# A change to a kernel

A Trainium2 kernel in raw Bass. Each change is traced through the code before it is run; then its result is given, and at the end why.

## The inputs

The reference program's inputs, by name, type and shape:

~~~text
x: float32 [4, 512, 128]
ctx_1024: float32 [4, 77, 128]
condB_tau: float32 [4]
fside_BxS2_0: float32 [4, 77]
condB_pt: float32 [4]
_lenS2: int32 [4]
L0_xcond_Wq: float32 [128, 128]
L0_xcond_bq: float32 [128]
L0_xcond_Wk: float32 [128, 128]
L0_xcond_bk: float32 [128]
L0_xcond_Wv: float32 [128, 128]
L0_xcond_bv: float32 [128]
L0_xcond_Wo: float32 [128, 128]
L0_xcond_bo: float32 [128]
L0_ffn_ln_gamma: float32 [128]
L0_ffn_ln_beta: float32 [128]
L0_ffn_Wr: float32 [8, 128]
L0_ffn_W12: float32 [8, 1024, 128]
L0_ffn_W3: float32 [8, 128, 512]
L1_xcond_Wq: float32 [128, 128]
L1_xcond_bq: float32 [128]
L1_xcond_Wk: float32 [128, 128]
L1_xcond_bk: float32 [128]
L1_xcond_Wv: float32 [128, 128]
L1_xcond_bv: float32 [128]
L1_xcond_Wo: float32 [128, 128]
L1_xcond_bo: float32 [128]
L1_ffn_w1: float32 [512, 128]
L1_ffn_conv_w: float32 [512, 1, 3]
L1_ffn_conv_b: float32 [512]
L1_ffn_w2: float32 [128, 512]
L2_xcond_W_a: float32 [128, 128]
L2_xcond_W_c: float32 [128, 256]
L2_ffn_Wqkv: float32 [6, 128, 3072]
L2_ffn_q_scale: float32 [6, 64]
L2_ffn_k_scale: float32 [6, 64]
L2_ffn_Wo: float32 [6, 1024, 128]
L2_ffn_ln_g: float32 [6, 128]
L2_ffn_ln_b: float32 [6, 128]
L2_ffn_W1: float32 [6, 128, 682]
L2_ffn_b1: float32 [6, 682]
L2_ffn_W2: float32 [6, 341, 128]
L2_ffn_b2: float32 [6, 128]
L3_xcond_Wq: float32 [128, 128]
L3_xcond_bq: float32 [128]
L3_xcond_Wk: float32 [128, 128]
L3_xcond_bk: float32 [128]
L3_xcond_Wv: float32 [128, 128]
L3_xcond_bv: float32 [128]
L3_xcond_Wo: float32 [128, 128]
L3_xcond_bo: float32 [128]
L3_ffn_Wg: float32 [8, 128]
L3_ffn_W1: float32 [8, 128, 512]
L3_ffn_b1: float32 [8, 512]
L3_ffn_W2: float32 [8, 512, 128]
L3_ffn_b2: float32 [8, 128]
~~~

## The kernel

This version passes the check below. Parts that the changes do not touch are left out, as marked.

~~~python
from contextlib import ExitStack
from itertools import chain
import numpy as np
import concourse.bass as bass
from concourse import mybir
F32 = mybir.dt.float32
BF16 = mybir.dt.bfloat16
I32 = mybir.dt.int32
U32 = mybir.dt.uint32
ALU = mybir.AluOpType
ACT = mybir.ActivationFunctionType
AX = mybir.AxisListType
B, S, D, L = 4, 512, 128, 77
NT = B * S // 128
H = 16
E = 8
DEPTH = 6
# ... lines 18 to 28 left out
def view(ap, pat, **k):
    return ap.rearrange(pat, **k)
# ... lines 31 to 46 left out
        self.K, self.base = K, {}
# ... lines 48 to 52 left out
    def at(self, event, n):
        return self.K.s[event], self.base[event] + n
# ... lines 55 to 57 left out
        self.mem = ctx.enter_context(nc.sbuf_tensor("mem", [128, self.words_in_all], F32))
        self.ps = ctx.enter_context(nc.psum_tensor("ps", [128, 8, 512], F32))
        self.at = 0
    def words(self, n):
        a = self.at
        self.at += n
        assert self.at <= self.words_in_all, self.at
        return self.mem[:, a:a + n]
# ... lines 66 to 71 left out
        self.nc, self.d, self.kept, self.slots, self.out = nc, d, kept, slots, out
        self.s, self.counted = Semaphores(nc, ctx), {}
        self.m = m = Memory(nc, ctx)
        self.ps = m.ps
        self.v, self.a, self.p = (Steps(self.s[n]) for n in ("vector_step", "scalar_step", "gpsimd_step"))
        words, tile3, tile4 = m.words, m.tile3, m.tile4
# ... lines 78 to 81 left out
        self.onesf = words(128)
# ... lines 83 to 122 left out
        words = self.m.words
# ... lines 124 to 177 left out
    def norm_steps(self, e, src, dst, b, event, ready=None, before_write=None):
# ... lines 179 to 203 left out
    def layernorm(self, e, src, dst, event, ready=None, before_write=None):
# ... lines 205 to 216 left out
def after(e, ends):
    for sem, value in ends:
        e.wait_ge(sem, value)
class Prologue:
    def __init__(self, K):
        self.K = K
        self.delta = Delta(K, "delta")
        self.ends = [(K.s["first_cleared"], 3), (K.s["tau_scaled"], 1)]
    def sync(self, e):
        K, d, first = self.K, self.K.d, self.K.s["first"]
# ... lines 227 to 259 left out
    def gpsimd(self, e):
        K = self.K
        e.memset(K.onesf, 1.0).then_inc(K.s["first_cleared"], 1)
# ... lines 263 to 265 left out
        K = self.K
# ... lines 267 to 276 left out
        self.K, self.name = K, name
        m = K.m
        m.at = K.late
# ... lines 280 to 284 left out
        K, v = self.K, self.K.v
# ... lines 286 to 302 left out
class CrossAttention:
    NU = 2 * NT
    TOTALS = dict(keys_mm=1, values_mm=1, keys=1, values=1, query_bias=1, ones_column=1, keys_spread=B, rows=NT,
                  rows_turned=B, cols=B, queries_mm=B, queries=B, scored=NU, lessened=NU, exped=NU, turn=2 * NU,
                  turned=2 * NU, weighed=NU, att=NT, out_turn=B, out_cols=B, projected=B, added=B)
    def __init__(self, K, n, where, before, arrive=None, last=None, delta=None):
        self.K, self.n, self.before, self.arrive, self.last, self.delta = K, n, before, arrive, last, delta
        self.w = K.xw[n]
        m = K.m
        m.at = where
        words, tile3, tile4 = m.words, m.tile3, m.tile4
# ... lines 314 to 321 left out
        self.oT = words(512)
# ... lines 323 to 325 left out
        self.ends = [s.at("added", B), s.at("out_cols", B)] + ([(K.s["constants"], 1)] if last else [])
    def tensor(self, e):
        K, s, w, ps = self.K, self.s, self.w, self.K.ps
        after(e, self.before)
        e.wait_ge(K.s["xw" + self.n], 128)
        e.matmul(ps[:, 7, 0:B * L], w["Wk"], view(K.ctxT, "p b l -> p (b l)"), start=True, stop=True,
                 skip_group_check=True).then_inc(s("keys_mm"), 1)
# ... lines 333 to 336 left out
        last.then_inc(s("values_mm"), 1)
        e.wait_ge(*s.at("keys", 1))
# ... lines 339 to 352 left out
    def pe_queries(self, e, b):
        K, s = self.K, self.s
# ... lines 355 to 357 left out
        e.matmul(K.ps[:, 7, :], self.w["Wq"], K.chunk(b), start=True, stop=True,
                 skip_group_check=True).then_inc(s("queries_mm"), 1)
    def pe_score(self, e, u):
        K, s = self.K, self.s
# ... lines 362 to 368 left out
        for j in range(2):
            o = K.ps[:, 2 * r + j, 0:4 * L]
            h0 = 8 * hf + 4 * j
            e.matmul(o, K.ones3[0:3, 0:128], view(K.dl3[0:3, b], "p h l -> p (h l)"), start=True, stop=False,
                     skip_group_check=True)
            last = e.matmul(o, self.qT[:, b, 128 * (i % 4):128 * (i % 4) + 128],
                            view(self.kbd[:, b, h0:h0 + 4, :], "p h l -> p (h l)"), start=False, stop=True,
                            skip_group_check=True)
        last.then_inc(s("scored"), 1)
    def pe_turn(self, e, u):
        K, s, r = self.K, self.s, u % 2
        e.wait_ge(*s.at("exped", u + 1))
        for j in range(2):
            if u == 0:
                if j == 0:
                    e.wait_ge(*s.at("values", 1))
# ... lines 385 to 390 left out
    def pe_weigh(self, e, u):
        K, s = self.K, self.s
        i, hf, r = u // 2, u % 2, u % 2
        b, z, m = i // 4, i % 2, i // 4
        av = view(K.ps[:, 6 + z, 0:144], "p (h c) -> p h c", h=H)
        e.wait_ge(*s.at("turned", 2 * u + 2))
        if u == 0:
            e.wait_ge(*s.at("ones_column", 1))
        if hf == 0:
            if i % 4 == 1 and b == 0:
                e.wait_ge(*s.at("queries", 1))
            elif i % 4 == 1:
                e.wait_ge(*s.at("added", b))
            elif i % 4 == 3 and b + 1 < B:
                e.wait_ge(*s.at("queries", b + 2))
            elif i >= 2:
                e.wait_ge(*s.at("att", i - 1))
        for h in range(8):
            last = e.matmul(av[:, 8 * hf + h, :], self.pts[r][0:L, h, :], self.vx[0:L, b, 8 * hf + h, :], start=True,
                            stop=True, skip_group_check=True)
        last.then_inc(s("weighed"), 1)
    def pe_project(self, e, b, part):
        K, s = self.K, self.s
# ... lines 414 to 417 left out
        e.wait_ge(*s.at("out_cols", b + 1))
# ... lines 419 to 423 left out
    def vector(self, e):
        K, s, v = self.K, self.s, self.K.v
# ... lines 426 to 433 left out
        e.wait_ge(*s.at("keys", 1))
# ... lines 435 to 467 left out
        K, ready = self.K, None
# ... lines 469 to 488 left out
    def v_attention(self, e, i):
        s, v, z = self.s, self.K.v, i % 2
        av = view(self.K.ps[:, 6 + z, 0:144], "p (h c) -> p h c", h=H)
        e.wait_ge(*s.at("weighed", 2 * i + 2))
# ... lines 493 to 499 left out
    def scalar(self, e):
        K, s, ps = self.K, self.s, self.K.ps
# ... lines 502 to 504 left out
        e.activation(self.kTs, ps[:, 7, 0:B * L], ACT.Identity, bias=self.w["bk"]).then_inc(s("keys"), 1)
        e.wait_ge(*s.at("values_mm", 1))
        e.activation(view(self.vx, "p b h e -> p (b h) e")[0:L, :, 0:8], view(ps[0:L, 6, :], "p (a c) -> p a c", c=8),
                     ACT.Copy).then_inc(s("values"), 1)
        e.wait_ge(*s.at("query_bias", 1))
        self.a_queries(e, 0)
        for u in range(self.NU + 6):
            if 1 <= u <= self.NU:
                self.a_turned(e, u - 1)
            if u < self.NU:
                e.wait_ge(*s.at("lessened", u + 1))
                e.activation(self.pb[u % 2], self.pb[u % 2], ACT.Exp).then_inc(s("exped"), 1)
            done, at = (u - 2) // 8 - 1, (u - 2) % 8
            if 0 <= done < B and at == 0:
                e.wait_ge(*s.at("out_turn", done + 1))
                e.activation(self.oT, ps[:, 7, :], ACT.Copy).then_inc(s("out_cols"), 1)
            if u < self.NU and u % 8 == 6 and u // 8 + 1 < B:
                self.a_queries(e, u // 8 + 1)
    def a_queries(self, e, b):
        K, s = self.K, self.s
        e.wait_ge(*s.at("rows_turned", b + 1))
        e.activation(K.chunk(b), K.ps[:, 7, :], ACT.Copy).then_inc(s("cols"), 1)
# ... lines 527 to 529 left out
    def a_turned(self, e, u):
        s, r = self.s, u % 2
        if u >= 2:
            e.wait_ge(*s.at("weighed", u - 1))
        for j in range(2):
            e.wait_ge(*s.at("turn", 2 * u + 1 + j))
            e.activation(view(self.pts[r][0:L, 4 * j:4 * j + 4, :], "p h c -> p (h c)"), self.K.ps[0:L, 4 + j, :],
                         ACT.Copy).then_inc(s("turned"), 1)
# ... lines 538 to 545 left out
    K.m.at = K.base
    return K.m.tile3(E, 1024), K.m.tile4(E, 4, 128)
def moe3_weights(K):
    K.m.at = K.base
    return K.m.tile3(E, 512), K.m.tile4(E, 4, 128), K.m.tile3(E, 4), K.m.tile3(E, 128)
class Experts:
    TOTALS = dict(rows=NT, rows_turned=B, cols=B, routed=1, lessened=1, exped=1, one_hot=2, counted=1, placed=1, fetchable=1,
# ... lines 553 to 556 left out
        self.K, self.tag, self.cap, self.k_major, self.before = K, tag, cap, k_major, before
        self.place_memory()
        words, tile3, tile4 = K.m.words, K.m.tile3, K.m.tile4
# ... lines 560 to 574 left out
        self.ends = [self.s.at("y", 2 * E)]
# ... lines 576 to 578 left out
        K, s = self.K, self.s
# ... lines 580 to 605 left out
    def v_places(self, e):
        K, s, v, ps = self.K, self.s, self.K.v, self.K.ps
# ... lines 608 to 622 left out
        for k in range(2):
            e.tensor_tensor(oh[:, k], bc(K.iota8, 1, NT), bc(ixf[:, k, :], 2, E), ALU.is_equal).then_inc(s("one_hot"), 1)
# ... lines 625 to 627 left out
        src, dst = a, c
        for d in (1, 2, 4, 8):
# ... lines 630 to 632 left out
            src, dst = dst, src
# ... lines 634 to 664 left out
    def tensor(self, e):
        K, s, ps = self.K, self.s, self.K.ps
# ... lines 667 to 674 left out
        for i in range(NT):
            last = e.matmul(ps[:, 2, E * i:E * i + E], K.tokens(i), self.router, start=True, stop=True,
                            skip_group_check=True)
# ... lines 678 to 683 left out
        e.matmul(ps[:, 1, 0:n], K.onesf, oh, start=True, stop=True, skip_group_check=True).then_inc(s("counted"), 1)
# ... lines 685 to 698 left out
        K, s, ps = self.K, self.s, self.K.ps
# ... lines 700 to 712 left out
    def pe_down(self, e, x):
# ... lines 714 to 719 left out
        for j in range(5):
            m = min(128, self.cap - 128 * j)
            o = self.K.ps[0:m, 6 + j // 4, 128 * (j % 4):128 * (j % 4) + 128]
            for c in range(4):
                last = e.matmul(o, self.hT[r][:, c, 128 * j:128 * j + m], self.down[:, x, c, :], start=c == 0, stop=c == 3,
                                skip_group_check=True)
        last.then_inc(s("down"), 1)
    def scalar(self, e):
# ... lines 728 to 732 left out
        e.activation(self.probs, self.probs, ACT.Exp).then_inc(s("exped"), 1)
        self.a_experts(e)
    def gpsimd(self, e):
        K, s = self.K, self.s
# ... lines 737 to 758 left out
        K, s = self.K, self.s
# ... lines 760 to 769 left out
        K, v = self.K, self.K.v
# ... lines 771 to 777 left out
class SwigluExperts(Experts):
    TOTALS = dict(Experts.TOTALS, first_norm=NT, silu=8 * E)
# ... lines 780 to 791 left out
        K = self.K
# ... lines 793 to 797 left out
        K, s = self.K, self.s
# ... lines 799 to 802 left out
    def pe_up(self, e, x, c):
        s, ps = self.s, self.K.ps
        for h, z in enumerate(self.halves):
# ... lines 806 to 810 left out
            e.matmul(ps[:, k, 0:n], self.W12[:, x, 128 * c:128 * c + 128], cols, start=True, stop=True,
                     skip_group_check=True)
            e.matmul(ps[:, k + 1, 0:n], self.W12[:, x, 512 + 128 * c:640 + 128 * c], cols, start=True, stop=True,
                     skip_group_check=True).then_inc(s("up"), 1)
    def v_experts(self, e):
        s, ps = self.s, self.K.ps
# ... lines 817 to 837 left out
        K, s, ps = self.K, self.s, self.K.ps
# ... lines 839 to 847 left out
        s, ps = self.s, self.K.ps
# ... lines 849 to 856 left out
    def a_out(self, e, x):
        s, ps, r = self.s, self.K.ps, x % 2
# ... lines 859 to 863 left out
        e.activation(view(self.ye[r][:, 0:4, :], "p t d -> p (t d)"), ps[:, 6, :], ACT.Copy).then_inc(s("y"), 1)
        e.activation(self.ye[r][0:self.cap - 512, 4, :], ps[0:self.cap - 512, 7, 0:128], ACT.Copy).then_inc(s("y"), 1)
class GeluExperts(Experts):
# ... lines 867 to 874 left out
        K = self.K
        self.W1, self.down, self.b1, self.b2 = moe3_weights(K)
        K.m.at = max(K.m.at, K.base + 12288)
# ... lines 878 to 883 left out
    def a_columns(self, e, b):
        K, s = self.K, self.s
        e.wait_ge(*s.at("rows_turned", b + 1))
        e.activation(K.chunk(b), K.ps[:, 6 + b % 2, :], ACT.Copy).then_inc(s("cols"), 1)
    def pe_up(self, e, x, c):
        s = self.s
        for h, z in enumerate(self.halves):
# ... lines 891 to 893 left out
            e.matmul(self.K.ps[:, cell % 6, 0:z.stop - z.start], self.W1[:, x, 128 * c:128 * c + 128],
                     self.xTe[x % 2][:, z], start=True, stop=True, skip_group_check=True).then_inc(s("up"), 1)
# ... lines 896 to 916 left out
        s, ps = self.s, self.K.ps
# ... lines 918 to 924 left out
        s, ps, r, m = self.s, self.K.ps, x % 2, self.cap - 512
# ... lines 926 to 933 left out
class ConvMlp:
    TOTALS = dict(weight_sums=2, weight_totals=1, first_weights=1, second_weights=1, padded=2, normed=NT, rows=NT,
# ... lines 936 to 938 left out
        self.K, self.before = K, before
        m = K.m
        m.at = K.base
        words, tile3, tile4 = m.words, m.tile3, m.tile4
        self.hp = tile4(B, 4, S + 2)
# ... lines 944 to 953 left out
        self.ends = [self.s.at("added", NT)]
    def vector(self, e):
        K, s = self.K, self.s
# ... lines 957 to 972 left out
        K, s, v, ws, wm, wr, wt = self.K, self.s, self.K.v, self.ws, self.wm, self.wr, self.wt
# ... lines 974 to 995 left out
        v(e.tensor_reduce(amax, src, AX.X, ALU.max, apply_absolute_value=True))
# ... lines 997 to 1004 left out
        K, s, v, XN = self.K, self.s, self.K.v, self.K.XN
# ... lines 1006 to 1021 left out
        K, s, v, b, c = self.K, self.s, self.K.v, n // 4, n % 4
# ... lines 1023 to 1048 left out
    def tensor(self, e):
        K, s, ps = self.K, self.s, self.K.ps
        after(e, self.before)
        e.wait_ge(*s.at("weight_sums", 2))
        e.matmul(ps[:, 0, 0:2], K.onesf, self.ws, start=True, stop=True,
                 skip_group_check=True).then_inc(s("weight_totals"), 1)
# ... lines 1055 to 1071 left out
    def pe_up(self, e, n):
# ... lines 1073 to 1077 left out
        e.matmul(self.K.ps[:, k, :], self.wq1[:, 128 * c:128 * c + 128], self.K.chunk(b), start=True, stop=True,
                 skip_group_check=True).then_inc(s("up"), 1)
    def pe_back(self, e, i):
# ... lines 1081 to 1089 left out
        last.then_inc(s("back"), 1)
# ... lines 1091 to 1101 left out
    def pe_down(self, e, i):
# ... lines 1103 to 1108 left out
        for c in range(4):
            last = e.matmul(self.K.ps[:, k, 0:128], self.q2T[:, r, c, :], self.wq2[:, c, :], start=c == 0, stop=c == 3,
                            skip_group_check=True)
        last.then_inc(s("down"), 1)
    def scalar(self, e):
        K, s, ps = self.K, self.s, self.K.ps
# ... lines 1115 to 1118 left out
        for n in range(4 * B + 14):
# ... lines 1120 to 1122 left out
            if n < 4 * B:
# ... lines 1124 to 1126 left out
                e.activation(self.hp[:, b, c, 1:S + 1], ps[:, c, :], ACT.Copy).then_inc(s("hidden_cols"), 1)
# ... lines 1128 to 1131 left out
            if 0 <= n - 6 < 4 * B:
                i = n - 6
                e.wait_ge(*s.at("back", i + 1))
                e.activation(self.hs[:, i // 4, i % 4, :], ps[:, 4 + i % 2, :], ACT.Copy).then_inc(s("hidden_rows"), 1)
# ... lines 1136 to 1142 left out
    def a_rows(self, e, b):
        K, s = self.K, self.s
        e.wait_ge(*s.at("rows_turned", b + 1))
        e.activation(K.chunk(b), K.ps[:, 6 + b % 2, :], ACT.Copy).then_inc(s("cols"), 1)
    def gpsimd(self, e):
        after(e, self.before)
        for t in (0, S + 1):
            e.memset(self.hp[:, :, :, t:t + 1], 0.0).then_inc(self.s("padded"), 1)
    def sync(self, e):
        pass
class WindowAttention:
    TOTALS = dict(offset=1, bell=1, rows=NT, rows_turned=B, cols=B, queries_mm=B, queries=B, scored=B, lessened=B, exped=B,
                  weights=B, turned=B, weight_cols=B, weighed=B, context=B, gate=B, gated=B, added=B)
    def __init__(self, K, before):
        self.K, self.before = K, before
        m = K.m
        m.at = K.base
        words, tile3 = m.words, m.tile3
# ... lines 1161 to 1164 left out
        self.mx = words(NT)
        self.sm = words(NT)
# ... lines 1167 to 1169 left out
        self.s = Events(K, self.TOTALS)
        self.ends = [self.s.at("added", B)]
    def vector(self, e):
        K, s = self.K, self.s
        after(e, self.before)
# ... lines 1175 to 1186 left out
        K, s, v = self.K, self.s, self.K.v
# ... lines 1188 to 1201 left out
    def v_attend(self, e, b):
        K, s, v, k = self.K, self.s, self.K.v, b % 2
        sb = self.sb[k]
        c = slice(4 * b, 4 * b + 4)
# ... lines 1206 to 1216 left out
    def v_weights(self, e, b):
        s, v, sb = self.s, self.K.v, self.sb[b % 2]
        c = slice(4 * b, 4 * b + 4)
# ... lines 1220 to 1229 left out
    def tensor(self, e):
        K, s, ps = self.K, self.s, self.K.ps
        after(e, self.before)
# ... lines 1233 to 1237 left out
        for b in range(B):
# ... lines 1239 to 1241 left out
            e.matmul(ps[:, 6 + b % 2, :], K.Wa, K.chunk(b), start=True, stop=True,
                     skip_group_check=True).then_inc(s("queries_mm"), 1)
        for b in range(B + 4):
            if b < B:
# ... lines 1246 to 1249 left out
                for j in range(4):
                    last = e.matmul(p[:, j, :], self.zT[:, b, 128 * j:128 * j + 128], K.ctxT[:, b, :], start=True, stop=True,
                                    skip_group_check=True)
# ... lines 1253 to 1261 left out
            if 0 <= b - 2 < B:
# ... lines 1263 to 1266 left out
                e.matmul(ps[:, k, :], K.ctxk[0:L, x, :], self.pT[x % 2][0:L], start=True, stop=True,
                         skip_group_check=True).then_inc(s("weighed"), 1)
            if 0 <= b - 3 < B:
                self.pe_gate(e, b - 3)
    def pe_gate(self, e, b):
        K, s, r = self.K, self.s, b % 2
# ... lines 1273 to 1277 left out
        for j in range(4):
            o = K.ps[:, 6 + r, 128 * j:128 * j + 128]
            e.matmul(o, self.cT[r][:, 128 * j:128 * j + 128], K.WcT[:, 0, :], start=True, stop=False, skip_group_check=True)
            last = e.matmul(o, K.tokens(4 * b + j), K.WcT[:, 1, :], start=False, stop=True, skip_group_check=True)
        last.then_inc(s("gate"), 1)
    def scalar(self, e):
        K, s, a, ps = self.K, self.s, self.K.a, self.K.ps
        after(e, self.before)
# ... lines 1286 to 1288 left out
        e.activation(self.gs, self.gs, ACT.Exp, scale=-1.0 / 128).then_inc(s("bell"), 1)
        for b in range(B):
            e.wait_ge(*s.at("rows_turned", b + 1))
            e.activation(K.chunk(b), ps[:, 6 + b % 2, :], ACT.Copy).then_inc(s("cols"), 1)
        for b in range(B):
            e.wait_ge(*s.at("queries_mm", b + 1))
            e.activation(self.zT[:, b, :], ps[:, 6 + b % 2, :], ACT.Copy).then_inc(s("queries"), 1)
        for b in range(B + 4):
            if b < B:
                e.wait_ge(*s.at("lessened", b + 1))
                e.activation(self.sb[b % 2], self.sb[b % 2], ACT.Exp).then_inc(s("exped"), 1)
            if 1 <= b <= B:
                x = b - 1
                e.wait_ge(*s.at("turned", x + 1))
                if x >= 2:
                    e.wait_ge(*s.at("weighed", x - 1))
                e.activation(self.pT[x % 2][0:L], ps[0:L, 2 + x % 2, :], ACT.Copy).then_inc(s("weight_cols"), 1)
            if 0 <= b - 2 < B:
                x = b - 2
                e.wait_ge(*s.at("weighed", x + 1))
                if x >= 2:
                    e.wait_ge(*s.at("gate", x - 1))
                e.activation(self.cT[x % 2], ps[:, 4 + x % 2, :], ACT.Copy).then_inc(s("context"), 1)
# ... lines 1312 to 1318 left out
        pass
    def sync(self, e):
        pass
class LocalTransformer:
    NU = 8 * DEPTH
# ... lines 1324 to 1336 stand in the diff
        m.at = K.base5
        words, tile3, tile4 = m.words, m.tile3, m.tile4
        self.Qbd = [view(words(2 * 8 * 4 * 64), "p (b c w h q) -> p b c w h q", b=2, c=8, w=4, h=2) for _ in range(2)]
        self.kT = [tile4(2, 8, 160) for _ in range(2)]
        self.clear = view(m.mem[:, K.base5:K.base5 + 2 * 4096], "p (r n) -> p r n", r=2)
        self.VN = [tile3(2, 1024) for _ in range(2)]
        self.VS = tile3(2, 1024)
        xn = view(K.XN, "p t d -> p (t d)")
# ... lines 1345 to 1351 stand in the diff
        self.mxs, self.sms = ([words(16) for _ in range(2)] for _ in range(2))
        self.warm = words(1)
        queries = view(self.Qbd[0], "p b c w h q -> p (b c w h q)")
        self.hT = tile3(3, 512), view(queries[:, 0:1536], "p (c n) -> p c n", c=3)
# ... lines 1356 to 1362 stand in the diff
        return hl, hl // 2, hl % 2, t4
    @staticmethod
    def windows(g):
        return (1, 3) if g % 2 == 0 else (0, 2)
    def columns(self, u, bb):
        hl, l, bp, t4 = self.place(u)
        return self.K.xT[:, 2 * bp + bb, 32 + 128 * t4:160 + 128 * t4]
    def beside(self, hl, w, when):
        f = hl - 1
        if hl + 1 < self.NF:
            if (w, when) in ((5, 0), (6, 0)):
                yield "turn_x", hl + 1, w - 5
            if (w, when) == (4, 2) and hl % 2 == 1:
                yield "tables", (hl + 1) // 2, 0
        if f >= 0:
            yield from {(0, 2): [("shift", f, 0)], (1, 0): [("stats", f, 0)], (1, 3): [("norm", f, 0)],
                        (2, 1): [("turn", f, 0), ("turn", f, 1)], (2, 2): [("up", f, 0)], (3, 1): [("up", f, 1)],
                        (3, 2): [("up", f, 2)], (4, 0): [("gate", f, 0)], (4, 1): [("down", f, 0), ("up", f, 3)],
                        (4, 2): [("up", f, 4)], (5, 0): [("up", f, 5), ("gate", f, 1)],
                        (5, 1): [("down", f, 1)]}.get((w, when), [])
# ... lines 1383 to 1390 stand in the diff
            for i in range(4):
                self.pe_rotate(e, r, i)
        for n in range(4):
            self.pe_values(e, 0, n)
# ... lines 1395 to 1399 left out
        for g in range(self.NG + 1):
            u, half = divmod(g, 2)
            hl, w = divmod(g, 8)
            this, last, turned, placed = g < self.NG, g >= 1, g + 3 < self.NG, g + 2 < self.NG
# ... lines 1404 to 1407 left out
                self.pe_beside(e, hl, w, 0)
                self.pe_scores(e, g, 0)
                self.pe_scores(e, g, 1)
            if turned:
# ... lines 1412 to 1419 stand in the diff
            if this:
                self.pe_beside(e, hl, w, 1)
            if half == 0 and last:
                self.pe_project(e, u - 1)
            if half == 1 and this and u + 1 < self.NU:
# ... lines 1425 to 1431 left out
        f = self.NF - 1
# ... lines 1433 to 1451 left out
    def pe_turn_x(self, e, hl, bb, k):
        s, b = self.s, 2 * (hl % 2) + bb
        if hl < 2:
            e.wait_ge(*s.at("x_normed", 8 * (b // 2) + 8))
        else:
            e.wait_ge(*s.at("mlp_added", 2 * (hl - 2) + bb + 1))
        after(e, self.freed[k])
        self.K.turn_rows(e, self.K.X, b, k).then_inc(s("x_turned"), 1)
        self.freed[k] = [s.at("x_cols", 2 * (2 * hl + bb) + 2)]
    def pe_rotate(self, e, r, i):
        s, (u, bb) = self.s, divmod(r, 2)
        hl, l, bp, t4 = self.place(u)
        o = (0, 1, 2, 5)[i]
        if i == 0 and t4 == 0:
            e.wait_ge(*s.at("x_cols", 2 * (2 * hl + bb) + 2))
            e.wait_ge(*self.K.l2_loaded(l))
        after(e, self.freed[o])
        e.matmul(self.K.ps[:, o, :], self.columns(u, bb), self.K.l2[l % 2]["Wqkv"][:, 512 * i:512 * i + 512], start=True,
                 stop=True, skip_group_check=True).then_inc(s("qk"), 1)
        self.freed[o] = [s.at("rotated_half", 8 * r + 2 * i + 2)]
    def pe_values(self, e, u, n):
        s, (bb, j) = self.s, divmod(n, 2)
        hl, l, bp, t4 = self.place(u)
        k = 3 + j
        after(e, self.freed[k])
        e.matmul(self.K.ps[:, k, :], self.columns(u, bb), self.K.l2[l % 2]["Wqkv"][:, 2048 + 512 * j:2560 + 512 * j],
                 start=True, stop=True, skip_group_check=True).then_inc(s("values_mm"), 1)
        self.freed[k] = [s.at("values", 4 * u + n + 1)]
    def pe_by_feature(self, e, r, i):
        s, ps, k, j = self.s, self.K.ps, i // 2, i % 2
# ... lines 1482 to 1484 left out
        after(e, self.freed[o])
# ... lines 1486 to 1489 left out
        self.freed[o] = [s.at("placed", 6 * r + (2, 4, 5, 6)[i])]
    def pe_scores(self, e, g, wi):
        s, ps, u = self.s, self.K.ps, g // 2
        ur, k, wn = u % 2, 3 + wi, self.windows(g)[wi]
        if wi == 0:
# ... lines 1495 to 1497 left out
        after(e, self.freed[k])
        mask = self.K.maskb[:, 1 if u % 4 == 0 and wn == 0 else 0, :]
        e.matmul(ps[:, k, :], self.K.identb, mask, start=True, stop=False, skip_group_check=True)
        for bb in range(2):
            for c in range(8):
                last = e.matmul(ps[64 * bb:64 * bb + 64, k, 64 * c:64 * c + 64],
                                view(self.Qbd[ur][:, bb, c, wn], "p h q -> p (h q)"),
                                self.kT[ur][:, bb, c, 32 * wn:32 * wn + 64], start=False, stop=c == 7, skip_group_check=True)
        last.then_inc(s("scored"), 1)
        self.freed[k] = [s.at("lessened", 2 * g + wi + 1)]
    def pe_turn_p(self, e, g, j):
        s, r, k = self.s, g % 2, 5 + j
        if j == 0:
            e.wait_ge(*s.at("soft", g + 1))
        after(e, self.freed[k])
        for c in range(4):
# ... lines 1514 to 1539 stand in the diff
    def pe_project(self, e, u):
        s, ps = self.s, self.K.ps
        hl, l, bp, t4 = self.place(u)
        e.wait_ge(*s.at("out_cols", 4 * u + 4))
        after(e, self.freed[3])
        for bb in range(2):
            for c in range(8):
                last = e.matmul(ps[:, 3, 128 * bb:128 * bb + 128], self.oT[:, c, bb, :], self.K.l2[l % 2]["Wo"][:, c, :],
                                start=c == 0, stop=c == 7, skip_group_check=True)
        last.then_inc(s("projected"), 1)
        self.freed[3] = [s.at("attention_added", u + 1)]
    def pe_shift(self, e, f):
        s, ps, X = self.s, self.K.ps, self.K.X
        bp = f % 2
        c = slice(8 * bp, 8 * bp + 8)
# ... lines 1555 to 1557 left out
        after(e, self.freed[7])
        e.matmul(ps[:, 7, :], self.K.shiftm, X[:, c, 64:128], start=True, stop=False, skip_group_check=True)
        e.matmul(o[:, :, 1:4, :], self.K.carrym, xs[:, :, 0:3, :], start=False, stop=True,
                 skip_group_check=True).then_inc(s("shift_mm"), 1)
        self.freed[7] = [s.at("mlp_shifted", f + 1)]
    def pe_turn(self, e, f, bb):
        s, k = self.s, 7 - bb
        e.wait_ge(*s.at("mlp_rows", 8 * f + 4 * bb + 4))
        after(e, self.freed[k])
# ... lines 1567 to 1569 left out
        self.freed[k] = [s.at("mlp_cols", 2 * f + bb + 1)]
    def pe_up(self, e, f, n):
        s, ps, (bb, c) = self.s, self.K.ps, divmod(n, 3)
# ... lines 1573 to 1576 left out
        after(e, self.freed[6])
        e.matmul(ps[0:m, 6, :], W1[:, 341 + 128 * c:341 + 128 * c + m], cols, start=True, stop=True,
                 skip_group_check=True).then_inc(s("mlp_up"), 1)
        after(e, self.freed[4])
        e.matmul(ps[0:m, 4, :], W1[:, 128 * c:128 * c + m], cols, start=True, stop=True,
                 skip_group_check=True).then_inc(s("mlp_up"), 1)
        self.freed[6] = [s.at("mlp_biased", 12 * f + 2 * n + 1)]
        self.freed[4] = [s.at("mlp_biased", 12 * f + 2 * n + 2)]
    def pe_down(self, e, f, bb):
        s, ps, z = self.s, self.K.ps, self.z(f, bb)
        e.wait_ge(*s.at("mlp_hidden", 6 * f + 3 * bb + 3))
        after(e, self.freed[7])
        for j in range(4):
            o = ps[:, 7, 128 * j:128 * j + 128]
            for c, m in enumerate(self.CHUNKS):
                e.matmul(o, self.hT[z][0:m, c, 128 * j:128 * j + 128], self.K.l2f["W2"][0:m, c, :], start=c == 0, stop=False,
                         skip_group_check=True)
            last = e.matmul(o, self.K.onesf[0:1, :], self.K.l2f["b2"][0:1], start=False, stop=True, skip_group_check=True)
        last.then_inc(s("mlp_down"), 1)
        self.freed[7] = [s.at("mlp_added", 2 * f + bb + 1)]
    def z(self, f, bb):
        return bb if f == self.NF - 1 else 0
    def vector(self, e):
        K, s = self.K, self.s
        after(e, self.before)
        K.layernorm(e, K.X, K.X, s("x_normed"), before_write=s.at("kept", 16))
# ... lines 1603 to 1610 left out
        for g in range(self.NG + 1):
            u, half = divmod(g, 2)
            hl, w = divmod(g, 8)
            this, last, turned, placed = g < self.NG, g >= 1, g + 3 < self.NG, g + 2 < self.NG
# ... lines 1615 to 1634 left out
            if half == 0 and last:
# ... lines 1636 to 1638 left out
        f = self.NF - 1
        self.v_stats(e, f)
        self.v_norm(e, f)
        for bb in range(2):
            self.v_gate(e, f, bb)
        for bb in range(2):
            self.v_down(e, f, bb)
        e.wait_ge(*s.at("back", 16))
        e.wait_ge(*s.at("mlp_added", 2 * self.NF))
        e.tensor_tensor(K.X, K.X, K.XN, ALU.add).then_inc(s("summed"), 1)
# ... lines 1649 to 1662 left out
    def v_rotate(self, e, r, i):
        K, s, v, (u, bb) = self.K, self.s, self.K.v, divmod(r, 2)
# ... lines 1665 to 1667 left out
        t1, hh = self.T1[bb][k], slice(8 * j, 8 * j + 8)
        src = h3(K.ps[:, (0, 1, 2, 5)[i], :])
        if i == 0 and t4 == 0:
            e.wait_ge(*s.at("tables", 6 * l + 6))
        if r >= 2 and j == 0:
            e.wait_ge(*s.at("by_feature", 4 * (r - 2) + 2 * k + 2))
        e.wait_ge(*s.at("squared", 4 * r + i + 1))
        e.tensor_tensor(h3(t1)[:, hh], src, bc(self.CT[:, t4, k, :], 1, 8), ALU.mult)
# ... lines 1676 to 1678 left out
        for a in range(2):
            e.tensor_tensor(h3(self.T2)[:, hh, 32 * a:32 * a + 32], src[:, :, 32 - 32 * a:64 - 32 * a],
# ... lines 1681 to 1703 left out
    def v_scores(self, e, g, wi):
        s, v, r = self.s, self.K.v, g % 2
        sc = view(self.K.ps[:, 3 + wi, :], "p (c j) -> p c j", c=8)
        m = self.mxs[r][:, 8 * wi:8 * wi + 8]
        e.wait_ge(*s.at("scored", 2 * g + wi + 1))
        if g >= 2 and wi == 0:
# ... lines 1710 to 1713 left out
        if g >= 2 and wi == 0:
            e.wait_ge(*s.at("p_turned", 2 * g - 2))
        e.tensor_tensor(self.PB[r][:, :, wi, :], sc, bc(m, 2, 64), ALU.subtract).then_inc(s("lessened"), 1)
# ... lines 1717 to 1725 left out
        e.reciprocal(self.sms[r], self.sms[r]).then_inc(s("inverses"), 1)
        self.fill()
    def v_turned_p(self, e, g):
        s = self.s
# ... lines 1730 to 1737 stand in the diff
        xv = view(X, "p (b t) c -> p b t c", t=4)[:, 2 * bp:2 * bp + 2, t4, :]
        e.wait_ge(*s.at("projected", u + 1))
        e.tensor_tensor(xv, xv, view(self.K.ps[:, 3, 0:256], "p (b c) -> p b c", b=2), ALU.add
                        ).then_inc(s("attention_added"), 1)
    def v_stats(self, e, f):
        K, s, v, bp = self.K, self.s, self.K.v, f % 2
        c = slice(8 * bp, 8 * bp + 8)
# ... lines 1745 to 1754 left out
        K = self.K
# ... lines 1756 to 1760 left out
        K, s, bp = self.K, self.s, f % 2
# ... lines 1762 to 1767 left out
    def v_gate(self, e, f, bb):
        s, z = self.s, self.z(f, bb)
        for c, m in enumerate(self.CHUNKS):
            e.wait_ge(*s.at("gelu", 6 * f + 3 * bb + c + 1))
            e.tensor_tensor(self.hT[z][0:m, c, :], self.hT[z][0:m, c, :], self.gl[z][c][0:m],
                            ALU.mult).then_inc(s("mlp_hidden"), 1)
    def v_down(self, e, f, bb):
        e.wait_ge(*self.s.at("mlp_down", 2 * f + bb + 1))
        self.K.add_rows(e, 2 * (f % 2) + bb, 7, self.s("mlp_added"))
# ... lines 1777 to 1783 stand in the diff
            for i in range(4):
                self.a_rotate(e, r, i)
        for n in range(4):
            self.a_values(e, 0, n)
# ... lines 1788 to 1791 left out
        for g in range(self.NG + 1):
            u, half = divmod(g, 2)
            hl, w = divmod(g, 8)
            this, last, turned, placed = g < self.NG, g >= 1, g + 3 < self.NG, g + 2 < self.NG
# ... lines 1796 to 1802 left out
            if this:
                fl = view(self.PB[g % 2], "p c b j -> p (c b j)")
                e.wait_ge(*s.at("lessened", 2 * g + 2))
                e.activation(fl, fl, ACT.Exp).then_inc(s("exped"), 1)
# ... lines 1807 to 1813 left out
            if half == 1 and this and u + 1 < self.NU:
# ... lines 1815 to 1820 left out
        f = self.NF - 1
# ... lines 1822 to 1824 left out
        for bb in range(2):
# ... lines 1826 to 1840 left out
    def a_turn_x(self, e, hl, bb, k):
        K, s, b = self.K, self.s, 2 * (hl % 2) + bb
        if hl >= 2:
            e.wait_ge(*s.at("mlp_up", 12 * (hl - 2) + 6 * bb + 6))
        e.wait_ge(*s.at("x_turned", 2 * hl + bb + 1))
        e.activation(K.xT[0:64, b, 32:32 + S], K.ps[0:64, k, :], ACT.Copy).then_inc(s("x_cols"), 1)
        e.activation(K.xT[64:128, b, 33:32 + S], K.ps[64:128, k, 0:S - 1], ACT.Copy).then_inc(s("x_cols"), 1)
    def a_rotate(self, e, r, i):
        s, k, j = self.s, i // 2, i % 2
        e.wait_ge(*s.at("qk", 4 * r + i + 1))
        if j == 0 and 2 * r + k >= 1:
            e.wait_ge(*s.at("square_sums", 2 * r + k))
        e.activation(self.SQ[:, 512 * j:512 * j + 512], self.K.ps[:, (0, 1, 2, 5)[i], :], ACT.Square
                     ).then_inc(s("squared"), 1)
    def a_values(self, e, u, n):
        s, (bb, j) = self.s, divmod(n, 2)
        if n == 0 and u >= 2:
            e.wait_ge(*s.at("weighed", 4 * u - 6))
        if n == 0 and u >= 1:
            e.wait_ge(*s.at("values_shifted", self.shifted(u - 1)))
        e.wait_ge(*s.at("values_mm", 4 * u + n + 1))
        e.activation(self.VN[u % 2][:, bb, 512 * j:512 * j + 512], self.K.ps[:, 3 + j, :], ACT.Copy).then_inc(s("values"), 1)
    def a_by_feature(self, e, r):
        s, ps, (u, bb) = self.s, self.K.ps, divmod(r, 2)
# ... lines 1865 to 1867 left out
        for i in range(4):
            j, o = i % 2, (2, 0, 1, 7)[i]
            e.wait_ge(*s.at("by_feature", 4 * r + i + 1))
            if i < 2:
                pv = view(ps[:, o, :], "p (c w q) -> p c w q", c=4, w=4)
                for hp in range(2):
                    q = slice(64 * hp, 64 * hp + 64)
                    e.activation(self.Qbd[ur][q, bb, 4 * j:4 * j + 4, :, hp, :], pv[q], ACT.Copy).then_inc(s("placed"), 1)
            else:
                if i == 2 and u >= 2:
                    e.wait_ge(*s.at("padded", u))
                e.activation(self.kT[ur][:, bb, 4 * j:4 * j + 4, 32:160], view(ps[:, o, :], "p (c q) -> p c q", c=4),
                             ACT.Copy).then_inc(s("placed"), 1)
    def a_turned_p(self, e, g):
# ... lines 1882 to 1901 stand in the diff
            e.wait_ge(*s.at("mlp_hidden", 6 * f))
        e.wait_ge(*s.at("shift_mm", f + 1))
        e.activation(self.K.XN[:, 0:8, 64:128], view(self.K.ps[:, 7, :], "p (t c) -> p t c", t=8), ACT.Copy
                     ).then_inc(s("mlp_shifted"), 1)
    def a_turn(self, e, f, bb):
        K, s, b = self.K, self.s, 2 * (f % 2) + bb
        if bb == 0:
            e.wait_ge(K.s["l2f"], 112 * (f // 2 + 1))
            e.wait_ge(*s.at("values_mm", 16 * (f + 1)))
# ... lines 1911 to 1913 left out
    def a_up(self, e, f, n):
        s, ps, (bb, c) = self.s, self.K.ps, divmod(n, 3)
        z, m, b1 = self.z(f, bb), self.CHUNKS[c], self.K.l2f["b1"]
        if z == 1:
            if c == 0:
                e.wait_ge(*s.at("scored", 2 * self.NG))
        elif c == 0 and bb == 1:
            e.wait_ge(*s.at("mlp_hidden", 6 * f + 3))
            e.wait_ge(*s.at("mlp_down", 2 * f + 1))
        elif c == 0:
            e.wait_ge(*s.at("mlp_turned", 2 * f + 2))
            if f >= 1:
                e.wait_ge(*s.at("mlp_down", 2 * f))
        e.wait_ge(*s.at("mlp_up", 12 * f + 2 * n + 1))
        e.activation(self.gl[z][c][0:m], ps[0:m, 6, :], ACT.Identity, bias=b1[0:m, 3 + c:4 + c]).then_inc(s("mlp_biased"), 1)
        e.wait_ge(*s.at("mlp_up", 12 * f + 2 * n + 2))
        e.activation(self.hT[z][0:m, c, :], ps[0:m, 4, :], ACT.Identity, bias=b1[0:m, c:c + 1]).then_inc(s("mlp_biased"), 1)
    def a_gate(self, e, f, bb):
        s, z = self.s, self.z(f, bb)
# ... lines 1933 to 1946 stand in the diff
                self.p_rotate(e, r, i)
            self.p_unit(e, r)
        for i in range(4):
            self.p_rotate(e, 2, i)
        self.p_pad(e, 0)
        for g in range(self.NG + 1):
            u, half = divmod(g, 2)
            hl, w = divmod(g, 8)
            this, last, turned, placed = g < self.NG, g >= 1, g + 3 < self.NG, g + 2 < self.NG
# ... lines 1956 to 1968 left out
            if placed and half == 1:
                self.p_pad(e, u + 1)
            if this:
                for what, f, n in self.beside(hl, w, 2):
                    if what == "shift":
                        self.p_kept(e, f)
                    elif what == "tables":
                        self.p_tables(e, f)
        self.p_kept(e, self.NF - 1)
    def p_tables(self, e, l):
        K, s, w = self.K, self.s, self.K.l2[l % 2]
# ... lines 1980 to 1982 left out
        for k in range(2):
            e.tensor_tensor(self.CT[:, :, k, :], K.rotc[:, :, k, :], bc(w["qs"][:, k, :], 1, 4),
                            ALU.mult).then_inc(s("tables"), 1)
            for a in range(2):
                e.tensor_tensor(self.SN[:, :, k, 32 * a:32 * a + 32], K.rots[:, :, k, 32 * a:32 * a + 32],
                                bc(w["qs"][:, k, 32 - 32 * a:64 - 32 * a], 1, 4), ALU.mult).then_inc(s("tables"), 1)
    def p_rotate(self, e, r, i):
        s, k, j = self.s, i // 2, i % 2
        t1, cols = self.T1[r % 2][k], slice(512 * j, 512 * j + 512)
# ... lines 1992 to 2009 left out
    def p_kept(self, e, f):
        K, s, bp = self.K, self.s, f % 2
        e.wait_ge(*s.at("attention_added", 4 * f + 4))
        if f >= 1:
            e.wait_ge(*s.at("mlp_hidden", 6 * f))
        e.tensor_copy(K.XN[:, 0:8, 0:64], K.X[:, 8 * bp:8 * bp + 8, 0:64]).then_inc(s("mlp_kept"), 1)
    def sync(self, e):
        K, s = self.K, self.s
        rows = K.kept.rearrange("(t p) d -> p t d", p=128)
        after(e, self.before)
        e.dma_start(rows, K.X).then_inc(s("kept"), 16)
        for g in range(self.NG + 1):
            u, half = divmod(g, 2)
            hl, w = divmod(g, 8)
            this, last = g < self.NG, g >= 1
            if half == 0 and last and (u - 1) % 8 == 7 and (u - 1) // 8 + 2 < DEPTH:
                l = (u - 1) // 8
                e.wait_ge(*s.at("projected", u))
                e.wait_ge(*s.at("tables", 6 * l + 6))
                K.load_l2(e, l + 2)
            if half == 0 and this:
                if u >= 1:
                    e.wait_ge(*s.at("weighed", 4 * u))
                if u % 4:
                    e.dma_start(self.VS[0:32], self.VN[1 - u % 2][96:128]).then_inc(s("values_shifted"), 16)
                e.wait_ge(*s.at("values", 4 * u + 4))
                e.dma_start(self.VS[32:128], self.VN[u % 2][0:96]).then_inc(s("values_shifted"), 16)
            if this and hl >= 2 and hl % 2 == 0 and w == 5 and hl // 2 < DEPTH:
                e.wait_ge(*s.at("mlp_down", 2 * (hl - 1) + 2))
                K.load_l2f(e, hl // 2)
        e.wait_ge(*s.at("mlp_added", 2 * self.NF))
        e.dma_start(K.XN, rows).then_inc(s("back"), 16)
class Output:
    def __init__(self, K, experts):
        self.K, self.experts = K, experts
    def vector(self, e):
        K = self.K
# ... lines 2047 to 2051 left out
        K = self.K
# ... lines 2053 to 2060 left out
class LoadLast:
    def __init__(self, K, before):
        self.K, self.before = K, before
    def sync(self, e):
        K = self.K
        after(e, self.before)
# ... lines 2067 to 2075 left out
def build(nc, d, kept, slots, out):
    ctx = ExitStack()
    with ctx:
        K = Kernel(nc, ctx, d, kept, slots, out)
# ... lines 2080 to 2087 left out
        attention0 = CrossAttention(K, "0", K.base + 12288, prologue.ends, last=later_constants)
        experts0 = SwigluExperts(K, attention0.ends)
        attention1 = CrossAttention(K, "1", K.base, experts0.ends, arrive=experts0.arrive)
        conv = ConvMlp(K, attention1.ends)
        window = WindowAttention(K, conv.ends)
        transformer = LocalTransformer(K, window.ends)
        load_last = LoadLast(K, transformer.ends)
        attention3 = CrossAttention(K, "3", K.base + 12288, transformer.ends, delta=Delta(K, "delta3"))
        experts3 = GeluExperts(K, attention3.ends)
# ... lines 2097 to 2116 left out
        def _(e):
            for stage in stages:
                stage.sync(e)
            for name, count in (("first", 96), ("xw0", 128), ("delta", 16), ("later", 176), ("zero", 160), ("moe0", 256),
                                ("xw1", 128), ("small", 160), ("l2_0", 144), ("l2_1", 144), ("l2f", 112 * DEPTH),
# ... lines 2122 to 2124 left out
def constants():
    n, dh = S, 64
    half = np.arange(0, dh, 2, dtype=np.float32)
# ... lines 2128 to 2187 left out
def declare(nc, arrays):
    d = {k: nc.dram_tensor("in_" + k, v.shape, mybir.dt.from_np(v.dtype), kind="ExternalInput").ap()
         for k, v in arrays.items()}
    kept = nc.dram_tensor("kept", (B * S, D), F32, kind="Internal").ap()
# ... lines 2192 to 2202 left out
~~~

## The check

Each version is built for the chip and then run in the instruction-level simulator with its race detector on. The run must end, and the outputs must be finite and agree with the reference within bounds. A version can fail by a data race, a semaphore race, a deadlock, NaN or inf, wrong values, a read of memory that it has not written, or a refusal by the build. The simulator fills memory that was never written with NaN and refuses most reads of bytes that still belong to an earlier tile. The race detector takes semaphore waits and drains, with what follows from them, as order. Queue order serves between TensorE's matmuls and transposes, except in the row-tile case below; on another engine it does not order a compute instruction's write after an earlier compute instruction's read, whatever the distance. It also counts as data races, when nothing orders them, two engines on one PSUM bank and 32-partition quadrant, reads included; two matmuls from different row tiles of one tiling mode into one bank and quadrant; and two Pool instructions in which different Q7 cores both read or both write the same 16 partitions, the cores being counted from each operand's start partition. A wait on an engine's compute instruction covers its earlier compute instructions. Most reads of SBUF or PSUM bytes last written under another tensor's name are refused, padding included.

## Change 1, to the kernel above

~~~diff
--- before.py
+++ after.py
@@ -1324,13 +1324,14 @@
     NG = 2 * NU
     NF = 2 * DEPTH
     CHUNKS = (128, 128, 85)
-    TOTALS = dict(cleared=4, kept=16, x_normed=NT, x_turned=2 * NF, x_cols=4 * NF, tables=6 * DEPTH, qk=4 * NG, squared=4 * NG,
+    TOTALS = dict(cleared=3, kept=16, x_normed=NT, x_turned=2 * NF, x_cols=4 * NF, tables=6 * DEPTH, qk=4 * NG, squared=4 * NG,
                   rotated_half=8 * NG, rotated=4 * NG, square_sums=2 * NG, q_unit=NG, k_unit=NG, by_feature=4 * NG,
                   placed=6 * NG, padded=NU, scored=2 * NG, lessened=2 * NG, exped=NG, inverses=NG, soft=NG, p_turned=2 * NG,
-                  p_cols=3 * NG, p_cols_too=NG, values_mm=4 * NU, values=4 * NU, values_shifted=16 * (2 * NU - NF),
+                  p_cols=NG, p_cols_too=NG, values_mm=4 * NU, values=4 * NU, values_shifted=16 * (2 * NU - NF),
                   weighed=2 * NG, out_cols=2 * NG, projected=NU, attention_added=NU, shift_mm=NF, mlp_shifted=NF,
                   mlp_kept=NF, mlp_rows=8 * NF, mlp_turned=2 * NF, mlp_cols=2 * NF, mlp_up=12 * NF, mlp_biased=12 * NF,
-                  gelu=6 * NF, mlp_hidden=6 * NF, mlp_down=2 * NF, mlp_added=2 * NF, back=16, summed=1)
+                  gelu=6 * NF, mlp_hidden=6 * NF, mlp_down=2 * NF, mlp_added=2 * NF, back=16, summed=1,
+                  warmed=2 * NF)
     def __init__(self, K, before):
         self.K, self.before = K, before
         m = K.m
@@ -1345,7 +1346,7 @@
         self.T1 = [[words(1024), words(1024)], [words(1024), xn[:, 1024:2048]]]
         self.T2, self.SQ = words(1024), words(1024)
         self.PB = [tile4(8, 2, 64) for _ in range(2)]
-        self.PT = view(words(2048), "p (c b h w q) -> p c b h w q", c=8, b=2, h=2, w=2)
+        self.PT = view(words(1024), "p (c b h q) -> p c b h q", c=8, b=2, h=2)
         self.oT = tile4(8, 2, 128)
         self.CT, self.SN = tile4(4, 2, 64), tile4(4, 2, 64)
         self.ss, self.sr, self.stmp = ([words(2 * H) for _ in range(2)] for _ in range(3))
@@ -1356,7 +1357,7 @@
         self.gl = [[xn[:, 0:512], xn[:, 512:1024], words(512)],
                    [queries[:, 1536 + 512 * c:2048 + 512 * c] for c in range(3)]]
         self.s = Events(K, self.TOTALS)
-        self.ends = [self.s.at("summed", 1)]
+        self.ends = [self.s.at("summed", 1), self.s.at("warmed", 2 * self.NF)]
     @staticmethod
     def place(u):
         hl, t4 = divmod(u, 4)
@@ -1383,8 +1384,8 @@
     def tensor(self, e):
         K, s = self.K, self.s
         after(e, self.before)
-        e.wait_ge(*s.at("cleared", 4))
-        self.freed = {k: [s.at("cleared", 4)] for k in range(8)}
+        e.wait_ge(*s.at("cleared", 3))
+        self.freed = {k: [s.at("cleared", 3)] for k in range(8)}
         for bb in range(2):
             self.pe_turn_x(e, 0, bb, 6 + bb)
         for r in range(2):
@@ -1412,8 +1413,7 @@
                 self.pe_rotate(e, g + 3, 0)
                 self.pe_rotate(e, g + 3, 1)
             if last:
-                self.pe_weigh(e, g - 1, 0)
-                self.pe_weigh(e, g - 1, 1)
+                self.pe_weigh(e, g - 1)
             if turned:
                 self.pe_rotate(e, g + 3, 2)
                 self.pe_rotate(e, g + 3, 3)
@@ -1514,26 +1514,30 @@
             last = e.transpose(self.K.ps[:, k, 128 * c:128 * c + 128], view(self.PB[r][:, 4 * j + c], "p b j -> p (b j)"),
                                self.K.ident)
         last.then_inc(s("p_turned"), 1)
-        self.freed[k] = [s.at("p_cols", 3 * g + (2, 3)[j])] + ([s.at("p_cols_too", g + 1)] if j else [])
-    def pe_weigh(self, e, g, bb):
+        self.freed[k] = [s.at("p_cols_too" if j else "p_cols", g + 1)]
+    def pe_weigh(self, e, g):
         s, ps, (u, half) = self.s, self.K.ps, divmod(g, 2)
-        k = 7 - bb
         src = self.VN[u % 2] if half == 0 else self.VS
-        if bb == 0:
-            e.wait_ge(*s.at("p_cols", 3 * g + 3))
-            e.wait_ge(*s.at("p_cols_too", g + 1))
-            if half == 0:
-                e.wait_ge(*s.at("values", 4 * u + 4))
-            else:
-                e.wait_ge(*s.at("values_shifted", self.shifted(u)))
-        after(e, self.freed[k])
-        for c in range(8):
-            for hp in range(2):
-                last = e.matmul(ps[64 * hp:64 * hp + 64, k, 64 * c:64 * c + 64],
-                                src[:, bb, 128 * c + 64 * hp:128 * c + 64 * hp + 64],
-                                view(self.PT[:, c, bb, hp], "p w q -> p (w q)"), start=True, stop=True, skip_group_check=True)
-        last.then_inc(s("weighed"), 1)
-        self.freed[k] = [s.at("out_cols", 2 * g + bb + 1)]
+        e.wait_ge(*s.at("p_cols", g + 1))
+        e.wait_ge(*s.at("p_cols_too", g + 1))
+        if half == 0:
+            e.wait_ge(*s.at("values", 4 * u + 4))
+        else:
+            e.wait_ge(*s.at("values_shifted", self.shifted(u)))
+        after(e, self.freed[7])
+        after(e, self.freed[6])
+        for bb in range(2):
+            for c in range(8):
+                for wi in range(2):
+                    for hp in range(2):
+                        keys, at = slice(64 * wi, 64 * wi + 64), 256 * bb + 32 * c
+                        last = e.matmul(ps[64 * hp:64 * hp + 64, 7 - wi, at:at + 32],
+                                        src[keys, bb, 128 * c + 64 * hp:128 * c + 64 * hp + 64],
+                                        self.PT[keys, c, bb, hp, :], start=True, stop=True, skip_group_check=True)
+                    if bb == 1 and c == 7:
+                        last.then_inc(s("weighed"), 1)
+        self.freed[7] = [s.at("out_cols", 2 * g + 1)]
+        self.freed[6] = [s.at("out_cols", 2 * g + 2)]
     @staticmethod
     def shifted(u):
         return 16 * (2 * (u + 1) - (u // 4 + 1))
@@ -1730,8 +1734,7 @@
         e.wait_ge(*s.at("p_turned", 2 * g + 2))
         if g >= 1:
             e.wait_ge(*s.at("weighed", 2 * g))
-        e.tensor_copy(view(self.PT[64:128, 4:8, :, :, 1, :], "p c b h q -> p (c b) h q"),
-                      view(self.K.ps[64:128, 6, :], "p (n h q) -> p n h q", h=2, q=32)).then_inc(s("p_cols_too"), 1)
+        e.tensor_copy(view(self.PT[:, 4:8], "p c b h q -> p (c b h q)"), self.K.ps[:, 6, :]).then_inc(s("p_cols_too"), 1)
     def v_project(self, e, u):
         s, X = self.s, self.K.X
         hl, l, bp, t4 = self.place(u)
@@ -1777,7 +1780,7 @@
     def scalar(self, e):
         s = self.s
         after(e, self.before)
-        e.wait_ge(*s.at("cleared", 4))
+        e.wait_ge(*s.at("cleared", 3))
         for bb in range(2):
             self.a_turn_x(e, 0, bb, 6 + bb)
         for r in range(2):
@@ -1882,20 +1885,17 @@
         s, ps = self.s, self.K.ps
         if g >= 1:
             e.wait_ge(*s.at("weighed", 2 * g))
-        for j, wi in ((0, 0), (0, 1), (1, 0)):
-            h, c = slice(64 * wi, 64 * wi + 64), slice(4 * j, 4 * j + 4)
-            e.wait_ge(*s.at("p_turned", 2 * g + j + 1))
-            e.activation(view(self.PT[h, c, :, :, wi, :], "p c b h q -> p (c b) h q"),
-                         view(ps[h, 5 + j, :], "p (n h q) -> p n h q", h=2, q=32), ACT.Copy).then_inc(s("p_cols"), 1)
+        e.wait_ge(*s.at("p_turned", 2 * g + 1))
+        e.activation(view(self.PT[:, 0:4], "p c b h q -> p (c b h q)"), ps[:, 5, :], ACT.Copy).then_inc(s("p_cols"), 1)
     def a_weighed(self, e, g):
         s, (u, half) = self.s, divmod(g, 2)
         if half == 0 and u >= 1:
             e.wait_ge(*s.at("projected", u))
-        for bb in range(2):
-            o = view(self.oT[:, :, bb, :], "p c (w s q) -> p c w s q", w=2, s=2)[:, :, :, 1 - half, :]
-            e.wait_ge(*s.at("weighed", 2 * g + bb + 1))
-            e.activation(o, view(self.K.ps[:, 7 - bb, :], "p (c w q) -> p c w q", c=8, w=2), ACT.Copy
-                         ).then_inc(s("out_cols"), 1)
+        for wi in range(2):
+            at = 64 * wi + 32 * (1 - half)
+            e.wait_ge(*s.at("weighed", 2 * g + wi + 1))
+            e.activation(view(self.oT, "p c b q -> p b c q")[:, :, :, at:at + 32],
+                         view(self.K.ps[:, 7 - wi, :], "p (b c q) -> p b c q", b=2, c=8), ACT.Copy).then_inc(s("out_cols"), 1)
     def a_shift(self, e, f):
         s = self.s
         if f >= 1:
@@ -1933,14 +1933,13 @@
         for c, m in enumerate(self.CHUNKS):
             e.wait_ge(*s.at("mlp_biased", 12 * f + 6 * bb + 2 * c + 2))
             e.activation(self.gl[z][c][0:m], self.gl[z][c][0:m], ACT.Gelu).then_inc(s("gelu"), 1)
-        e.activation(self.warm, self.K.onesf[:, 0:1], ACT.Exp)
+        e.activation(self.warm, self.K.onesf[:, 0:1], ACT.Exp).then_inc(s("warmed"), 1)
     def gpsimd(self, e):
         K, s = self.K, self.s
         after(e, self.before)
         e.memset(K.xT[:, :, 32:33], 0.0).then_inc(s("cleared"), 1)
         e.memset(self.VS, 0.0).then_inc(s("cleared"), 1)
         e.memset(self.clear, 0.0).then_inc(s("cleared"), 1)
-        e.memset(view(self.PT, "p c b h w q -> p (c b h w q)"), 0.0).then_inc(s("cleared"), 1)
         self.p_tables(e, 0)
         for r in range(2):
             for i in range(4):
~~~

### Trace

1. The diff, in order.
   - TOTALS: `cleared` 4→3, `p_cols` 3·NG→NG, new `warmed=2*NF`.
   - `PT` shrinks from 2048 to 1024 words and loses its `w` axis, so later buffers move down 1024 words.
   - `ends` also waits for `warmed`.
   - `tensor` and `scalar` wait for `cleared` 3.
   - `pe_weigh` becomes one call per g, with 64-row contractions into banks 7 (wi=0) and 6 (wi=1).
   - `pe_turn_p` frees bank 5 by `p_cols` and bank 6 by `p_cols_too`.
   - `v_turned_p` copies all of bank 6 and `a_turned_p` all of bank 5.
   - `a_weighed` runs per wi.
   - `a_gate` increments `warmed`.
   - The gpsimd memset of PT goes.

2. Layout of PT. `pe_scores` writes rows (bb, h, q) with 64 keys per window. `pe_turn_p` transposes `view(self.PB[r][:, 4 * j + c], "p b j -> p (b j)")`, so bank 5+j holds partitions 64·wi+key and columns 128·c+(bb h q). PT[:, 4j:4j+4] flattened is 4·2·2·32 = 512 columns in the order (c b h q), the same order. Both copies are contiguous, 128 partitions by 512, and agree with the bank.

3. Is every PT byte written before its first read, now that the memset is gone? For g=0 scalar writes c 0..3 and vector c 4..7, on all 128 partitions. `pe_weigh` waits `e.wait_ge(*s.at("p_cols", g + 1))` and the same for `p_cols_too`. The old zeros only padded the off-diagonal window, which a 64-row contraction does not touch. The two writes cover all 1024 words.

4. Arithmetic of the product. Half 0 uses windows (1, 3), and kT columns 32·wn..32·wn+64 start at token −32, so window 1 is tokens 0..63 and window 3 tokens 64..127. These are VN rows 64·wi..64·wi+63. For half 1, VS row r holds token r−32, so windows 0 and 2 are rows 0..63 and 64..127. lhsT is [64 keys, 64], rhs `self.PT[keys, c, bb, hp, :]` is [64, 32], and the output is [64, 32] at partition 64·hp and column 256·bb+32·c. The last write (bb=1, c=7) covers 480..511. For each wi and hp, 2·8·32 = 512 columns fill the bank. The sum equals the old block-diagonal one.

5. Operand legality. lhsT and rhs both start at partition 0 or 64, and the output at 0 or 64. The Trainium skill's TensorE page ties the row tile to the operands' start partition and the column tile to the output's, at multiples of 32. Each output lies inside one bank, 128 bytes per partition. Every matmul is its own group with `start=True`; clearing the bits does not clear data, so earlier columns survive.

6. Do two row tiles meet in one bank and quadrant? The instruction sequence for one c is wi=0 hp=0 (bank 7, partitions 0–63), wi=0 hp=1 (bank 7, 64–127), wi=1 hp=0 (bank 6), wi=1 hp=1 (bank 6). Bank `7 - wi` ties row tile 0 to bank 7 and row tile 64 to bank 6. So no pair of this product shares a bank across row tiles. Other users of banks 6 and 7 are separated by `after(e, self.freed[7])` and `after(e, self.freed[6])` before the loop, and by the new `freed` entries after it.

7. Semaphore `weighed`. Two increments per call, at bb=1, c=7: wi=0 gives 2g+1, wi=1 gives 2g+2. For g=0: 1, 2; g=47: 95, 96; g=95: 191, 192 = 2·NG. Could the wi=1 increment meet a wait for 2g+1? The increments come from different row tiles, but the Trainium skill's TensorE page states that matmuls start and end in program order even when packed, so wi=0 finishes first. At 2g+1 bank 7 is complete, and scalar reads bank 7 while PE can only still be writing bank 6.

8. `a_weighed`. Destination oT as (b, c, q) sliced at 64·wi+32·(1−half); source (b c q). The old index was w·64+(1−half)·32, the same position. `out_cols` rises 2g+1 after bank 7 and 2g+2 after bank 6, matching `freed[7]` and `freed[6]`. `pe_project` waits 4u+4, which is both halves of u. Overwriting oT still waits `projected` u.

9. Reuse of PT and V. Both PT writers at g≥1 wait `weighed` 2g, the end of call g−1. `a_values` waits 4u−6, the end of call g=2u−4, the last `pe_weigh` call that reads that VN slot. The VS DMA waits 4u, the end of g=2u−1. All remain exact.

10. Deadlock: bank 6's wait now precedes the bank 7 work. That could hurt only if freeing bank 6 needed `weighed` 2g+1. The printed waits on odd values are only in `a_weighed` wi=0, whose next wait is 2g+2. A scalar step behind it would have been stuck behind the old second call too. Other printed waits on `weighed` are even. The order change adds no cycle.

11. Banks 5 and 6. Scalar now reads bank 5 only and vector bank 6 only. `freed[5]` is `p_cols` g+1 and `freed[6]` is `p_cols_too` g+1; each covers its sole reader, ending with 96 = NG. The scalar wait on `p_turned` 2g+2 has gone, but it guarded only the bank 6 read. Its Exp in PB is ordered by `lessened`, which vector gives after `p_turned` 2g−2.

12. `cleared`: three memsets remain, and both printed waits and the initial `freed` ask for 3. Whether a left-out line asks for 4 is not shown.

13. `warmed`: `a_gate` gives three `gelu` per call and the total is 6·NF = 72, so 24 calls, equal to 2·NF. Its increments come from one engine. It closes the moved `warm` word against later stages that wait for `ends`.

14. Moved buffers lie inside the same `mem` tensor, and their printed writers on vector, scalar and gpsimd begin with `after(e, self.before)`. Space shrinks.

15. The riskiest new access is the 64-row matmuls of two row tiles issued back to back; `7 - wi` keeps them in separate banks, and the two increments on one semaphore rest on in-order completion. All counts and layouts closed, so the forecast is that the version passes, with slight doubt over left-out lines.

Verdict before the run: it passes the check (chance of passing: 88 in 100).

### Result

The version passed the check. It also gave the right result on a Trainium2 chip.

## Why change 1 passed

A near version failed with a data race:

~~~text
RaceCondition: Single-core race (core 0)
WRITE(mem) without proper synchronization with prior op WRITE(mem) which is Activation instruction #2291, but this WRITE is only synchronized with Activation instructions through #2290.
Prior Instruction I-18195 : ACT Activation out=[dt.float32@mem_set+49822:[[53100, 128], [1, 1]]] in=[dt.float32@mem_set+6408:[[53100, 128], [1, 1]], 0, 1, 0] func=ActivationFunctionType.Exp 
[cut]
~~~

From that version to this one:

~~~diff
--- before.py
+++ after.py
@@ -1331,5 +1331,6 @@
                   weighed=2 * NG, out_cols=2 * NG, projected=NU, attention_added=NU, shift_mm=NF, mlp_shifted=NF,
                   mlp_kept=NF, mlp_rows=8 * NF, mlp_turned=2 * NF, mlp_cols=2 * NF, mlp_up=12 * NF, mlp_biased=12 * NF,
-                  gelu=6 * NF, mlp_hidden=6 * NF, mlp_down=2 * NF, mlp_added=2 * NF, back=16, summed=1)
+                  gelu=6 * NF, mlp_hidden=6 * NF, mlp_down=2 * NF, mlp_added=2 * NF, back=16, summed=1,
+                  warmed=2 * NF)
     def __init__(self, K, before):
         self.K, self.before = K, before
@@ -1357,5 +1358,5 @@
                    [queries[:, 1536 + 512 * c:2048 + 512 * c] for c in range(3)]]
         self.s = Events(K, self.TOTALS)
-        self.ends = [self.s.at("summed", 1)]
+        self.ends = [self.s.at("summed", 1), self.s.at("warmed", 2 * self.NF)]
     @staticmethod
     def place(u):
@@ -1933,5 +1934,5 @@
             e.wait_ge(*s.at("mlp_biased", 12 * f + 6 * bb + 2 * c + 2))
             e.activation(self.gl[z][c][0:m], self.gl[z][c][0:m], ACT.Gelu).then_inc(s("gelu"), 1)
-        e.activation(self.warm, self.K.onesf[:, 0:1], ACT.Exp)
+        e.activation(self.warm, self.K.onesf[:, 0:1], ACT.Exp).then_inc(s("warmed"), 1)
     def gpsimd(self, e):
         K, s = self.K, self.s
~~~

The easiest place to break was the scratch word `warm`. `PT` shrinks from `words(2048)` to `words(1024)`, so every word that `LocalTransformer` allocates after it, `warm` included, sits 1024 words lower. The message puts the near version's Exp output at word 49822; with the old `PT` that would be 50846.

In the near version `e.activation(self.warm, self.K.onesf[:, 0:1], ACT.Exp)` had no increment, and `ends` held only `summed`. That chain runs `gelu`, `mlp_hidden`, `mlp_down`, `mlp_added`, `summed`; it reaches the last Gelu, likely Activation #2290, and not the Exp after it, #2291 (I-18195). Another write to `mem` then met that word unordered. The cut message does not name it; likely it is a write in a stage that starts on `transformer.ends`.

Here the Exp carries `.then_inc(s("warmed"), 1)`, and `ends` adds `self.s.at("warmed", 2 * self.NF)`: 24 calls of `a_gate`, value 24, so waiting for `ends` covers the last Exp.

The deciding rule is from the check: waits make order, with what follows from them, and a wait on a compute instruction covers it and its engine's earlier compute instructions, not a later one such as this Exp. The unchanged kernel had the same bare Exp; likely its higher address protected it, but the later allocations are left out.

The trace in hindsight. The forecast was right. Step 13 decided it: it recounts three `gelu` per call, 72 in all, hence 24 calls equal to `2*NF`, and says `warmed` closes the moved word against stages that wait for `ends`. The near version's message confirms that this line is needed. Step 15 ranked the two-row-tile matmuls as riskiest; no run shown breaks them.

Step 12 left open whether an unseen line still asks for `cleared` 4; a wait for a fourth increment that never comes would hang, so the pass settles it. Step 14 spoke only of printed writers; the pass settles the rest for the checker.

To carry over. When a buffer shrinks and later allocations slide down, check every write that raises no semaphore, scratch outputs included: the wait that hands the memory to the next stage must cover that instruction, not only the one before it.
